# A change to a kernel

A Trainium2 kernel in Tile. Each change is traced through the code before it is run; then its result is given, and at the end why.

## The inputs

The reference program's inputs, by name, type and shape:

~~~text
L0_attn_inputs: float32 [8, 512, 128]
L0_attn_wq0: float32 [128, 128]
L0_attn_wq1: float32 [128, 128]
L0_attn_wk0: float32 [128, 128]
L0_attn_wk1: float32 [128, 128]
L0_attn_wv: float32 [128, 128]
L0_attn_wo: float32 [128, 128]
L0_attn_l0: float32 [8]
L0_attn_l1: float32 [8]
L0_attn_l2: float32 [8]
L0_attn_l3: float32 [8]
L0_attn_ln_w: float32 [16, 8]
L0_attn_ln_b: float32 [16, 8]
L0_ffn_gate_w: float32 [128, 4]
L0_ffn_gate_b: float32 [4]
L0_ffn_sw1: float32 [2, 128, 512]
L0_ffn_sb1: float32 [2, 512]
L0_ffn_sw2: float32 [2, 512, 128]
L0_ffn_sb2: float32 [2, 128]
L0_ffn_rw1: float32 [4, 128, 512]
L0_ffn_rb1: float32 [4, 512]
L0_ffn_rw2: float32 [4, 512, 128]
L0_ffn_rb2: float32 [4, 128]
L1_attn_Wq: float32 [128, 128]
L1_attn_bq: float32 [128]
L1_attn_Wk: float32 [128, 128]
L1_attn_bk: float32 [128]
L1_attn_Wv: float32 [128, 128]
L1_attn_bv: float32 [128]
L1_attn_Wo: float32 [128, 128]
L1_attn_bo: float32 [128]
L1_ffn_router_w: float32 [64, 128]
L1_ffn_correction_bias: float32 [64]
L1_ffn_up_w: float32 [64, 128, 64]
L1_ffn_down_w: float32 [64, 64, 128]
L1_ffn_shared_up_w: float32 [128, 256]
L1_ffn_shared_down_w: float32 [256, 128]
L2_attn_ln_w: float32 [128]
L2_attn_ln_b: float32 [128]
L2_attn_Wq: float32 [128, 128]
L2_attn_Wk: float32 [128, 128]
L2_attn_Wv: float32 [128, 256]
L2_attn_conv_q: float32 [128, 4]
L2_attn_conv_k: float32 [128, 4]
L2_attn_conv_v: float32 [256, 4]
L2_attn_Wb: float32 [128, 4]
L2_attn_Wa: float32 [128, 4]
L2_attn_A_log: float32 [4]
L2_attn_dt_bias: float32 [4]
L2_attn_Wg: float32 [128, 256]
L2_attn_norm_w: float32 [64]
L2_attn_Wo: float32 [256, 128]
L2_ffn_gate_w: float32 [128, 8]
L2_ffn_gate_b: float32 [8]
L2_ffn_w1: float32 [8, 128, 512]
L2_ffn_b1: float32 [8, 512]
L2_ffn_w2: float32 [8, 512, 128]
L2_ffn_b2: float32 [8, 128]
L3_attn_Wq: float32 [128, 1024]
L3_attn_Wk: float32 [128, 1024]
L3_attn_Wv: float32 [128, 1024]
L3_attn_Wo: float32 [1024, 128]
L3_attn_bo: float32 [128]
L3_attn_rel_pos_bias: float32 [16, 128]
L3_ffn_w_gate: int32 [384, 128]
L3_ffn_w_up: int32 [384, 128]
L3_ffn_w_down: int32 [128, 384]
~~~

## The kernel

This version passes the check below. Parts that the changes do not touch are left out, as marked.

~~~python
from contextlib import ExitStack
import concourse.bass as bass
import concourse.tile as tile
from concourse import mybir
from concourse.masks import make_identity
from concourse._compat import with_exitstack
F32 = mybir.dt.float32
I32 = mybir.dt.int32
AF = mybir.ActivationFunctionType
ALU = mybir.AluOpType
AX = mybir.AxisListType
B, S, D = 8, 512, 128
P = 128
NT = S // P
H8 = 16
NEG = -3.0e38
def bcast(ap, axis, n):
    ap = ap.unsqueeze(axis)
    shape = list(ap.shape)
    shape[axis] = n
    return ap.to_broadcast(shape)
@with_exitstack
def tile_kernel(ctx: ExitStack, tc: tile.TileContext, w: dict, out: bass.AP):
    nc = tc.nc
    V, G, A, T = nc.vector, nc.gpsimd, nc.scalar, nc.tensor
    const = ctx.enter_context(tc.tile_pool(name="const", bufs=1))
    xpool = ctx.enter_context(tc.tile_pool(name="xpool", bufs=1))
    wk = None
    sm = ctx.enter_context(tc.tile_pool(name="sm", bufs=4))
    fw = None
    keep = ctx.enter_context(tc.tile_pool(name="keep", bufs=1, space=bass.MemoryType.DRAM))
    shared = {}
    psS = psT = psA = None
    Ttag = "T"
    def psum_pools(lx, n, shared=False):
        nonlocal psS, psT, psA, Ttag
        pool = lambda k, bufs: lx.enter_context(tc.tile_pool(name=f"ps{k}{n}", bufs=bufs, space=bass.MemoryType.PSUM))
        psS = pool("S", 6 if shared else 4)
        psT, Ttag = (psS, "S") if shared else (pool("T", 2), "T")
        psA = pool("A", 2)
    xs = []
    for b in range(B):
        x = xpool.tile([P, NT, D], F32, tag=f"x{b}", name=f"x{b}")
        nc.sync.dma_start(x, w["L0_attn_inputs"][b].rearrange("(t p) d -> p t d", p=P))
        xs.append(x)
    ident = const.tile([P, P], F32, name="ident")
    make_identity(nc, ident)
# ... lines 48 to 51 left out
    G.affine_select(out=lower, in_=lower, compare_op=ALU.is_gt, fill=0.0, base=0,
                    pattern=[[1, 8], [-1, 8]], channel_multiplier=0)
    blk = const.tile([P, 4], F32, name="blk")
    G.memset(blk, 1.0)
    G.affine_select(out=blk, in_=blk, compare_op=ALU.is_ge, fill=0.0, base=0, pattern=[[-32, 4]], channel_multiplier=1)
    G.affine_select(out=blk, in_=blk, compare_op=ALU.is_ge, fill=0.0, base=31, pattern=[[32, 4]], channel_multiplier=-1)
    n_evac = [0]
    def evac(dst, src):
        n_evac[0] += 1
        if n_evac[0] % 2:
            A.copy(dst, src)
        else:
            V.tensor_copy(dst, src)
    def mm(out_, lhsT, rhs, start=True, stop=True):
        T.matmul(out_, lhsT, rhs, start=start, stop=stop)
    def row_bcast(pool, src, n, name):
        t = pool.tile([P, n], F32, name=name)
        nc.sync.dma_start(t, src.partition_broadcast(P))
        return t
    def rsqrt(dst, src, scale, eps):
# ... lines 72 to 74 left out
        V.tensor_scalar(x, src, scale, eps, ALU.mult, ALU.add)
        V.tensor_scalar(dst.bitcast(I32), x.bitcast(I32), 1, None, ALU.logical_shift_right)
        V.tensor_scalar(dst.bitcast(I32), dst.bitcast(I32), -1, 0x5F3759DF, ALU.mult, ALU.add)
        for _ in range(3):
# ... lines 79 to 81 left out
    def layernorm(src, name, tag="xn", bufs=None):
        st = sm.tile([P, NT, 6], F32, tag="lnst", name=f"st{name}")
        mv = sm.tile([P, NT, 2], F32, tag="lnmv", name=f"mv{name}")
        rs = sm.tile([P, NT], F32, tag="lnrs", name=f"rs{name}")
        for t in range(NT):
            V.bn_stats(st[:, t, :], src[:, t, :])
            V.bn_aggr(mv[:, t, :], st[:, t, :])
        rsqrt(rs, mv[:, :, 1], 1.0, 1e-5)
        xn = wk.tile([P, NT, D], F32, tag=tag, name=f"{tag}{name}", bufs=bufs)
        for t in range(NT):
            V.tensor_scalar(xn[:, t, :], src[:, t, :], mv[:, t, 0:1], rs[:, t : t + 1], ALU.subtract, ALU.mult)
        return xn
    def transposed(src, tag, name, pool=None, bufs=None):
        pt = psT.tile([P, S], F32, tag=Ttag, name=f"pt{name}")
        for t in range(NT):
            T.transpose(pt[:, t * P : (t + 1) * P], src[:, t, :], ident)
        dst = (pool or wk).tile([P, S], F32, tag=tag, name=name, bufs=bufs)
        evac(dst, pt)
        return dst
    def top(k, wts, E, name, first=None):
        gt = sm.tile([P, NT, E, E], F32, tag="rk1", name=f"gt{name}", bufs=2)
        eq = sm.tile([P, NT, E, E], F32, tag="rk2", name=f"eq{name}", bufs=2)
# ... lines 104 to 108 left out
        rank = sm.tile([P, NT, E], F32, tag="rank", name=f"rank{name}", bufs=2)
        V.tensor_reduce(rank, gt, AX.X, ALU.add)
        if first is not None:
            V.tensor_scalar(first, rank, 0.5, None, ALU.is_lt)
        V.tensor_scalar(rank, rank, k - 0.5, None, ALU.is_lt)
        return rank
    def softmax_gate(xnT, gw, gb, E, name):
        pl = psT.tile([P, S], F32, tag=Ttag, name=f"pl{name}")
        for t in range(NT):
            mm(pl[:, t * E : (t + 1) * E], xnT[:, t * P : (t + 1) * P], gw)
        lg = sm.tile([P, NT, E], F32, tag="lg", name=f"lg{name}", bufs=2)
        V.tensor_tensor(lg, pl[:, 0 : NT * E].rearrange("p (t e) -> p t e", e=E), bcast(gb, 1, NT), ALU.add)
        m = sm.tile([P, NT], F32, tag="lgm", name=f"lgm{name}", bufs=2)
        V.tensor_reduce(m, lg, AX.X, ALU.max)
        V.tensor_tensor(lg, lg, bcast(m, 2, E), ALU.subtract)
        A.activation(lg, lg, AF.Exp)
        V.tensor_reduce(m, lg, AX.X, ALU.add)
        V.reciprocal(m, m)
        V.tensor_tensor(lg, lg, bcast(m, 2, E), ALU.mult)
        return lg
    def weights_T(wts, E, name):
        pt = psT.tile([P, S], F32, tag=Ttag, name=f"pw{name}")
        for t in range(NT):
            T.transpose(pt[0:E, t * P : (t + 1) * P], wts[:, t, :], ident)
# ... lines 133 to 157 stand in the diff
        t = pool.tile([P, H8, 32], F32, name=name)
        G.memset(t, 0.0)
        G.tensor_copy(t[:, :, 0:8], raw.rearrange("p (h k) -> p h k", k=8))
        return t
    def columns(pool, parts, n, name):
        raw = wk.tile([P, D], F32, tag="raw", name=f"raw{name}")
        at = 0
        for src, k in parts:
            nc.sync.dma_start(raw[at : at + k, :], src)
            at += k
        pt = psT.tile([P, S], F32, tag=Ttag, name=f"ptc{name}")
        T.transpose(pt[:, 0:n], raw[0:n, :], ident[0:n, 0:n])
        dst = pool.tile([P, n], F32, name=name)
        evac(dst, pt[:, 0:n])
        return dst
    def loaded(pool, shape, src, name, tag=None):
        t = pool.tile(shape, F32, name=name, tag=tag or name)
        nc.sync.dma_start(t, src)
        return t
    def values(xnT, wv, name, bias=None):
        v = wk.tile([P, NT, S], F32, tag="v", name=f"v{name}", bufs=1)
        for t in range(NT):
            pv = psS.tile([P, S], F32, tag="S", name=f"pv{name}_{t}")
            mm(pv, xnT[:, t * P : (t + 1) * P], wv.rearrange("p h k -> p (h k)"))
            if bias is None:
                evac(v[:, t, :], pv)
# ... lines 184 to 198 stand in the diff
            t = fw.tile([P, 2, S], F32, tag="fw", name=f"{name}{e}")
            nc.sync.dma_start(t[:, 0, :], w1[e])
            nc.sync.dma_start(t[:, 1, :].rearrange("p (c o) -> p c o", o=D), w2[e].rearrange("(c p) o -> p c o", p=P))
            tiles.append(t)
        return tiles
    def layer0():
        nonlocal wk
        with ExitStack() as lx:
            lp = lx.enter_context(tc.tile_pool(name="l0", bufs=1))
            psum_pools(lx, 0, shared=True)
            wk = lx.enter_context(tc.tile_pool(name="wk0", bufs=2))
            dram = lx.enter_context(tc.tile_pool(name="dram0", bufs=2, space=bass.MemoryType.DRAM))
            c = dict(lp=lp, dram=dram)
            for n in ("wq0", "wk0", "wq1", "wk1", "wv", "wo"):
                c[n] = loaded(lp, [P, D], w[f"L0_attn_{n}"], f"l0{n}")
            c["gw"] = loaded(lp, [P, 4], w["L0_ffn_gate_w"], "l0gw")
            c["gb"] = row_bcast(lp, w["L0_ffn_gate_b"], 4, "l0gb")
            c["lnw"] = row_bcast(lp, w["L0_attn_ln_w"].rearrange("h k -> (h k)"), D, "l0lnw")
            c["lnb"] = row_bcast(lp, w["L0_attn_ln_b"].rearrange("h k -> (h k)"), D, "l0lnb")
# ... lines 218 to 223 left out
            A.activation(ld, ld, AF.Exp)
# ... lines 225 to 237 left out
            av = psA.tile([P, S], F32, tag="A", name="av0", bufs=1)
# ... lines 239 to 250 left out
            def step(gen, n=1):
                for _ in range(n):
                    next(gen, None)
# ... lines 254 to 257 left out
            with tc.manual_schedule(engines={mybir.EngineType.PE}):
# ... lines 259 to 265 left out
                ffn = ffn0(c)
# ... lines 267 to 270 left out
                for b in range(B):
# ... lines 272 to 287 left out
                    drain(greatest, values, gate, done)
                    done = finish0(b, c)
                drain(ffn, done)
    def score_rows(lp, dram):
        KA, QA = ([[[lp.tile([P, S], F32, name=f"l0{n}A{i}{m}{g}") for g in range(4)] for m in range(2)] for i in range(2)]
                  for n in "kq")
        row = lp.tile([1, H8], F32, name="l0slr")
# ... lines 295 to 333 left out
        at = 0
# ... lines 335 to 343 left out
        xn = layernorm(xs[b], f"0_{b}", bufs=1)
        yield
        xnT = transposed(xn, "xnT", f"xnT0_{b}", bufs=3)
# ... lines 347 to 350 left out
                pp = psS.tile([P, S], F32, tag="S", name=f"p{n}0_{b}_{m}")
# ... lines 352 to 361 left out
        pv = psS.tile([P, S], F32, tag="S", name=f"pv0_{b}")
# ... lines 363 to 375 left out
    def attention0_greatest(b, c):
        KA, QA = c["KA"][b % 2], c["QA"][b % 2]
        mx = {}
        def to_row(i):
            g, m = divmod(i, 2)
            pt = psS.tile([P, S], F32, tag="S", name=f"pmx{b}_{i}")
# ... lines 382 to 388 left out
            mx[i] = sm.tile([P, NT, 4], F32, tag="mx", name=f"mx0_{b}_{i}")
            for qb in range(NT):
                N = (qb + 1) * P
                pss = [psS.tile([P, S], F32, tag="S", name=f"ps0_{b}_{i}_{qb}_{j}") for j in range(4)]
# ... lines 393 to 404 left out
        KA, QA, VT, av = c["KA"][b % 2], c["QA"][b % 2], c["VT"][b % 3], c["av"]
# ... lines 406 to 419 left out
            pt = psS.tile([P, S], F32, tag="S", name=f"pth0_{b}_{i}")
# ... lines 421 to 437 left out
                Pt = [wk.tile([P, 2, S], F32, tag="PT", name=f"PT0_{b}_{i}_{kb}_{k}", bufs=4) for k in range(2)]
                pss = [psS.tile([P, S], F32, tag="S", name=f"pt0_{b}_{i}_{kb}_{j}") for j in range(4)]
# ... lines 440 to 479 left out
        aT = transposed(H2, "hsq", f"aT0_{b}", bufs=1)
        yield
        s_ps = psS.tile([P, S], F32, tag="S", name=f"s0_{b}")
        for t in range(NT):
            mm(s_ps[:, t * P : (t + 1) * P], aT[:, t * P : (t + 1) * P], c["wo"])
        s_sb = wk.tile([P, NT, D], F32, tag="s_sb", name=f"s0sb_{b}", bufs=1)
# ... lines 486 to 489 left out
        pt = psS.tile([P, S], F32, tag="S", name=f"pg0_{b}")
# ... lines 491 to 509 left out
    def ffn0(c):
        N = 24
        C, hs, pos = {}, {}, {}
# ... lines 513 to 515 left out
        def up(b, u):
# ... lines 517 to 521 left out
            ph = psS.tile([P, S], F32, tag="S", name=f"ph0_{b}_{u}")
# ... lines 523 to 528 left out
        def down(b, u):
            e, f = divmod(u, 4)
            if u == 0:
                pos[b] = psA.tile([P, S], F32, tag="O", name=f"po0_{b}", bufs=1)
                mm(pos[b], c["b2"], c["wT"][b], start=True, stop=False)
            mm(pos[b], c["ex"][e][:, 1, f * P : (f + 1) * P], hs.pop((b, u)), start=False, stop=u == N - 1)
            if u == N - 1:
                th = wk.tile([P, S], F32, tag="th", name=f"th0_{b}")
                A.activation(th, pos[b], AF.Tanh, scale=0.5)
                V.scalar_tensor_tensor(th, th, 1.0, pos[b], ALU.add, ALU.mult)
                c["po"][b] = th
        units = [(b, u) for b in range(B) for u in range(N)]
        lag = 2
        for i in range(len(units) + lag):
            if i < len(units):
                up(*units[i])
            if i >= lag:
                down(*units[i - lag])
            yield
    def layer1():
        nonlocal wk
        with ExitStack() as lx:
            lp = lx.enter_context(tc.tile_pool(name="l1", bufs=1))
            psum_pools(lx, 1, shared=True)
            wk = lx.enter_context(tc.tile_pool(name="wk1", bufs=2))
            dram = lx.enter_context(tc.tile_pool(name="dram1", bufs=2, space=bass.MemoryType.DRAM))
            c = dict(lp=lp, dram=dram)
            for n in "qkvo":
                c["w" + n] = loaded(lp, [P, D], w[f"L1_attn_W{n}"], f"l1w{n}")
            c["bo"], c["bv"] = (row_bcast(lp, w[f"L1_attn_b{n}"], D, f"l1b{n}") for n in "ov")
# ... lines 559 to 563 left out
            for i in range(8):
# ... lines 565 to 569 left out
                ex.append(t)
            c["ex"] = ex
            c["su"] = loaded(lp, [P, 2 * P], w["L1_ffn_shared_up_w"], "l1su")
# ... lines 573 to 588 left out
            av = psA.tile([P, S], F32, tag="A", name="av1", bufs=1)
# ... lines 590 to 593 left out
            def step(gen, n=1):
                for _ in range(n):
                    next(gen, None)
            shared["bias"] = position_rows(lp)
            with tc.manual_schedule(engines={mybir.EngineType.PE}):
# ... lines 599 to 606 left out
                ffn = ffn1(c)
                for _ in attention1_greatest(0, c):
                    step(ffn, 2)
                for b in range(B):
                    values = attention1_values(b, c)
                    greatest = attention1_greatest(b + 1, c) if b + 1 < B else selected(c)
                    inputs, routed = (attention1_inputs(b + 2, c), route(b + 2, c)) if b + 2 < B else (iter(()), iter(()))
# ... lines 614 to 631 left out
        xn = layernorm(xs[b], f"1_{b}", bufs=1)
        yield
        xnT = transposed(xn, "xnT", f"xnT1_{b}", bufs=3)
# ... lines 635 to 639 left out
            pp = psS.tile([P, S], F32, tag="S", name=f"p{n}1_{b}")
# ... lines 641 to 649 left out
        pv = psS.tile([P, S], F32, tag="S", name=f"pv1_{b}")
# ... lines 651 to 657 left out
        pm = psS.tile([P, S], F32, tag="S", name=f"pm{b}")
        for t in range(NT):
            mm(pm[:, H8 * t : H8 * (t + 1)], flat["q"][:, t * P : (t + 1) * P], ks[:, 0:H8])
        at = H8 * b
# ... lines 662 to 670 left out
    def attention1_greatest(b, c):
        KA, QA = c["KA"][b % 2], c["QA"][b % 2]
        nm = {}
# ... lines 674 to 677 left out
            pt = psS.tile([P, S], F32, tag="S", name=f"pnm{b}_{g}")
# ... lines 679 to 684 left out
        for g in range(4):
            nm[g] = wk.tile([P, 4, NT], F32, tag="nm", name=f"nm{b}_{g}")
            for qb in range(NT):
                pss = [psS.tile([P, S], F32, tag="S", name=f"ps1_{b}_{g}_{qb}_{j}") for j in range(4)]
                for j in range(4):
                    rows = slice(32 * j, 32 * j + 32)
# ... lines 691 to 697 left out
    def attention1_values(b, c):
        KA, QA, VT, av = c["KA"][b % 2], c["QA"][b % 2], c["VT"][b % 3], c["av"]
        Hh = c["lp"].tile([P, NT, H8, 8], F32, name=f"H1_{b}")
# ... lines 701 to 710 left out
            pt = psS.tile([P, S], F32, tag="S", name=f"pth1_{b}_{g}")
# ... lines 712 to 717 left out
        for g in range(4):
            for kb in range(NT):
                Pt = [wk.tile([P, 2, S], F32, tag="PT", name=f"PT1_{b}_{g}_{kb}_{i}", bufs=4) for i in range(2)]
                pss = [psS.tile([P, S], F32, tag="S", name=f"pt1_{b}_{g}_{kb}_{j}") for j in range(4)]
                for j in range(4):
                    rows = slice(32 * j, 32 * j + 32)
# ... lines 724 to 730 left out
        while later:
            for f in [later.pop(0) for _ in range(len(later))]:
                f()
    def selected(c):
        lp = c["lp"]
# ... lines 736 to 738 left out
        for at in range(0, n, 8):
            V.max(m8, work)
            if n - at < 8:
                V.memset(m8[:, n - at :], NEG)
            V.match_replace(work, m8, work, NEG)
            yield
        V.tensor_scalar(work, work, NEG, None, ALU.is_equal)
        M = lp.tile([P, NT, P], F32, name="M")
        pt = psT.tile([P, S], F32, tag=Ttag, name="ptM")
        for t in range(NT):
            T.transpose(pt[:, t * P : (t + 1) * P], work[:, t * P : (t + 1) * P], ident)
        evac(M, pt.rearrange("p (t c) -> p t c", c=P))
        c["M"] = M
    def outputs1(c):
        aTs = {}
        def first(b):
            Hm = wk.tile([P, NT, H8, 8], F32, tag="h", name=f"Hm{b}", bufs=4)
            G.tensor_tensor(Hm, c["H"][b], bcast(c["M"][:, :, H8 * b : H8 * (b + 1)], 3, 8), ALU.mult)
            aTs[b] = transposed(Hm.rearrange("p t h k -> p t (h k)"), "aT", f"aT1_{b}")
        def second(b):
            s_ps = psS.tile([P, S], F32, tag="S", name=f"s1_{b}")
            for t in range(NT):
                mm(s_ps[:, t * P : (t + 1) * P], aTs[b][:, t * P : (t + 1) * P], c["wo"])
            gt = wk.tile([P, NT, D], F32, tag="gt", name=f"gl1_{b}")
            nc.sync.dma_start(gt, c["gs"][b])
            s_sb = wk.tile([P, NT, D], F32, tag="h", name=f"s1sb_{b}", bufs=4)
            V.tensor_tensor(s_sb, s_ps.rearrange("p (t d) -> p t d", d=D), bcast(c["bo"], 1, NT), ALU.add)
            V.tensor_tensor(s_sb, s_sb, gt, ALU.mult)
            G.tensor_tensor(xs[b], xs[b], s_sb, ALU.add)
        for b in range(B + 1):
            if b < B:
                first(b)
            if b:
                second(b - 1)
    def route(b, c):
        nm = f"1_{b}"
        xnT, cb = c["xnT"][b], c["cb"]
        pl = psT.tile([P, S], F32, tag=Ttag, name=f"pl{nm}")
        for t in range(NT):
            mm(pl[:, t * 64 : (t + 1) * 64], xnT[:, t * P : (t + 1) * P], c["rw"])
        sc = wk.tile([P, NT, 64], F32, tag="sc", name=f"sc{nm}", bufs=1)
        A.activation(sc, pl[:, 0 : NT * 64].rearrange("p (t e) -> p t e", e=64), AF.Tanh, scale=0.5)
        V.tensor_scalar(sc, sc, 0.5, 0.5, ALU.mult, ALU.add)
# ... lines 782 to 785 left out
        m1 = sm.tile([P, NT * 8], F32, tag="m1", name=f"m1{nm}", bufs=2)
        m2 = sm.tile([P, NT * 8], F32, tag="m2", name=f"m2{nm}", bufs=2)
        cnt = sm.tile([P, NT * 8], F32, tag="cnt", name=f"cnt{nm}", bufs=2)
# ... lines 789 to 822 left out
    def ffn1(c):
        N = 34
        C, hs, pos = {}, {}, {}
# ... lines 826 to 836 left out
        def up(b, u):
            if u % 2 == 0:
                weights(b, u + 2)
            ph = psS.tile([P, S], F32, tag="S", name=f"ph1_{b}_{u}")
            mm(ph, next(iter(maps(b, u))), c["xnT"][b])
# ... lines 842 to 847 left out
        def down(b, u):
            if u == 0:
                pos[b] = psA.tile([P, S], F32, tag="O", name=f"po1_{b}", bufs=1)
            mm(pos[b], tuple(maps(b, u))[1], hs.pop((b, u)), start=u == 0, stop=u == N - 1)
            if u == N - 1:
                th = wk.tile([P, S], F32, tag="th", name=f"th1_{b}", bufs=1)
# ... lines 854 to 856 left out
        def gate(b, th):
            pt = psS.tile([P, S], F32, tag="S", name=f"pg1_{b}")
# ... lines 859 to 864 left out
            c["gs"].append(gd)
        units = [(b, u) for b in range(B) for u in range(N)]
        lag = 2
        for i in range(len(units) + lag):
            if i < len(units):
                up(*units[i])
            if i >= lag:
                b, u = units[i - lag]
                th = down(b, u)
                if u == N - 1:
                    ended = (b, th)
                if u == 2 and b or i == len(units) + lag - 1:
                    gate(*ended)
            yield
    CAP = int(1.25 * B * S / 8)
    def layer2():
        nonlocal wk, fw
        with ExitStack() as lx:
            lp = lx.enter_context(tc.tile_pool(name="l2", bufs=1))
            psum_pools(lx, 2, shared=True)
            fw = lx.enter_context(tc.tile_pool(name="fw2", bufs=3))
            wk = lx.enter_context(tc.tile_pool(name="wk2", bufs=1))
            dram = lx.enter_context(tc.tile_pool(name="dram2", bufs=1, space=bass.MemoryType.DRAM))
            c = dict(lp=lp, dram=dram, units={})
            c["xn_d"] = dram.tile([B * S, D], F32, name="l2xn_d")
# ... lines 890 to 893 left out
            c["gw"] = loaded(lp, [P, 8], w["L2_ffn_gate_w"], "l2gw")
            c["gb"] = row_bcast(lp, w["L2_ffn_gate_b"], 8, "l2gb")
            def step(gen, n=1):
                for _ in range(n):
                    next(gen, None)
            def drain(*gens):
                for gen in gens:
                    for _ in gen:
                        pass
            with tc.manual_schedule(engines={mybir.EngineType.PE}):
# ... lines 904 to 907 left out
                with tc.tile_pool(name="route2", bufs=1) as rp:
# ... lines 909 to 916 left out
                with tc.tile_pool(name="ex2", bufs=1) as ep:
# ... lines 918 to 920 left out
                    N = 2 * NT
# ... lines 922 to 941 left out
        lp = c["lp"]
# ... lines 943 to 978 left out
        lp = c["lp"]
        wc = lp.tile([P, 4, S], F32, name="l2wc")
        for i, (n, k) in enumerate((("k", 0), ("q", 0), ("v", 0), ("v", 1))):
            raw = wk.tile([P, D], F32, tag="th", name=f"l2raw{i}", bufs=2)
# ... lines 983 to 985 left out
            pt = psS.tile([P, S], F32, tag="S", name=f"ptw{i}")
# ... lines 987 to 990 left out
            pt = psS.tile([P, S], F32, tag="S", name=f"ptv{i}")
# ... lines 992 to 999 left out
        wo = loaded(lp, [P, 2, D], w["L2_attn_Wo"].rearrange("(c p) o -> p c o", p=P), "l2wo")
# ... lines 1001 to 1014 left out
        lp = c["lp"]
        c["rs2"] = lp.tile([P, B, NT], F32, name="rs2")
        c["lg"] = lp.tile([P, B * NT, 8], F32, name="l2lg")
        pl = psA.tile([P, S], F32, tag="A", name="pl2", bufs=1)
# ... lines 1019 to 1040 left out
                pt = psS.tile([P, S], F32, tag="S", name=f"pxn2_{b}")
                for t in range(NT):
                    T.transpose(pt[:, t * P : (t + 1) * P], xn[:, t, :], ident)
                xnT = wk.tile([P, S], F32, tag="th", name=f"xnT2_{b}", bufs=2)
# ... lines 1045 to 1051 left out
        N = B * NT
# ... lines 1053 to 1055 left out
        G.iota(iota, pattern=[[1, n40]], base=0, channel_multiplier=0, allow_small_or_imprecise_dtypes=True)
        base = tile_("base", 8)
        G.iota(base, pattern=[[CAP, 8]], base=-8 * CAP - 1, channel_multiplier=0, allow_small_or_imprecise_dtypes=True)
        token = tile_("token", N)
        G.iota(token, pattern=[[P, N]], base=0, channel_multiplier=1, allow_small_or_imprecise_dtypes=True)
# ... lines 1061 to 1088 left out
        pt = psS.tile([P, S], F32, tag="S", name="prk2")
# ... lines 1090 to 1103 left out
        keep, row = b_, a
# ... lines 1105 to 1108 left out
        c["row"] = c["lp"].tile([P, 2, N], I32, name="l2row")
        c["wt"] = c["lp"].tile([P, 2, N], F32, name="l2wt2")
# ... lines 1111 to 1116 left out
            V.tensor_scalar(c["row"][:, i, :], m, 8.0 * CAP + 0.25, None, ALU.add)
            V.tensor_tensor(tmp, wts, first, ALU.mult)
            V.tensor_reduce(c["wt"][:, i, :], tmp, AX.X, ALU.add)
# ... lines 1120 to 1129 left out
        pr = psA.tile([P, S], F32, tag="O", name="pr2", bufs=1)
# ... lines 1131 to 1156 left out
        lp = c["lp"]
# ... lines 1158 to 1174 left out
            pt = [psS.tile([P, S], F32, tag="S", name=f"pxin{e}_{i}") for i in range(2)]
# ... lines 1176 to 1187 left out
                    ph = psS.tile([P, S], F32, tag="S", name=f"ph2_{e}_{f}_{i}")
# ... lines 1189 to 1197 left out
                pe = psS.tile([P, S], F32, tag="S", name=f"pe2_{e}_{first}")
# ... lines 1199 to 1240 left out
        nm = f"2_{u}"
# ... lines 1242 to 1250 left out
        pt = psS.tile([P, S], F32, tag="S", name=f"pnT{nm}")
# ... lines 1252 to 1263 left out
        rows = lambda ch, back: nb[back][:, ch, :]
        pb = psS.tile([P, S], F32, tag="S", name=f"pba{nm}")
# ... lines 1266 to 1271 left out
            pp = psS.tile([P, S], F32, tag="S", name=f"py{nm}_{ch}")
            for back in range(4):
                mm(pp, rows(ch, back), c["wc"][:, 3 - back, :], start=back == 0, stop=back == 3)
            th = wk.tile([P, S], F32, tag="th", name=f"thy{nm}_{ch}", bufs=2)
# ... lines 1276 to 1317 left out
        nm = f"2_{u}"
# ... lines 1319 to 1323 left out
            pp = psS.tile([P, 4, 4, 32], F32, tag="S", name=f"p{n}{nm}")
# ... lines 1325 to 1339 left out
        for _ in range(3):
# ... lines 1341 to 1350 left out
            pp = psS.tile([P, 16, 32], F32, tag="S", name=f"pY{nm}_{n}")
# ... lines 1352 to 1357 left out
            pp = psS.tile([P, 16, 32], F32, tag="S", name=f"pU{nm}_{n}")
# ... lines 1359 to 1374 left out
        A.activation(y, y, AF.Exp, scale=-1.0)
# ... lines 1376 to 1392 left out
        pt = psS.tile([P, S], F32, tag="S", name=f"pgw{u}")
# ... lines 1394 to 1401 left out
        pd = psS.tile([P, S], F32, tag="S", name=f"pd{u}")
# ... lines 1403 to 1407 left out
    def delta_scan(u, c):
# ... lines 1409 to 1413 left out
        for ch in range(4):
            nm = f"2_{u}_{ch}"
            st, Vb = c["st"], r["Vb"][:, ch]
            pk = psA.tile([P, 4, 64], F32, tag="A", name=f"pk{nm}", bufs=1)
# ... lines 1418 to 1439 left out
            po = psS.tile([P, 4, 64], F32, tag="S", name=f"po{nm}")
# ... lines 1441 to 1445 left out
    def delta_output(u, c):
# ... lines 1447 to 1456 left out
        xn = wk.tile([P, 4, D], F32, tag="xnU", name=f"xnr{nm}", bufs=2)
# ... lines 1458 to 1462 left out
        for k in range(2):
            pg = psS.tile([P, S], F32, tag="S", name=f"pg{nm}_{k}")
            mm(pg, c["g"][:, k * P : (k + 1) * P], r["n0"].rearrange("p c i -> p (c i)"))
            th = wk.tile([P, S], F32, tag="th", name=f"thg{nm}_{k}", bufs=2)
# ... lines 1467 to 1471 left out
            for ch in range(4):
                T.transpose(pt[:, ch].rearrange("p s i -> p (s i)"), o[:, ch, 2 * k : 2 * k + 2, :].rearrange("p h k -> p (h k)"), ident)
            x = wk.tile([P, 4, 4, 32], F32, tag="oT", name=f"oT{nm}_{k}", bufs=2)
            V.tensor_tensor(x.rearrange("p s c i -> p c s i"), pt, gg, ALU.mult)
            oT.append(x)
            yield
        s_ps = psS.tile([P, S], F32, tag="S", name=f"s{nm}")
        for s in range(4):
            for k in range(2):
                mm(s_ps[:, s * P : (s + 1) * P], oT[k][:, s].rearrange("p c i -> p (c i)"), c["o"][:, k, :], start=k == 0, stop=k == 1)
        s_sb = wk.tile([P, 4, D], F32, tag="s", name=f"s_sb{nm}", bufs=2)
        V.tensor_tensor(s_sb, s_ps.rearrange("p (s d) -> p s d", d=D), xn, ALU.add)
        nc.sync.dma_start(c["s_d"][u], s_sb.rearrange("p s d -> p (s d)"))
        r["s"] = True
        yield
    def layer3():
# ... lines 1488 to 1506 stand in the diff
        raw = pool.tile([H8, P], F32, name="l3rel")
        nc.sync.dma_start(raw, w["L3_attn_rel_pos_bias"])
        V.memset(row, NEG)
        V.tensor_scalar(row[:, S - P : S], raw, 1.0 / 64.0, None, ALU.mult)
        V.tensor_copy(row[:, 0 : S - P], row[:, S - P : S - P + 1].to_broadcast([H8, S - P]))
        flat = keep.tile([H8, P * n], F32, name="l3flat")
        nc.sync.dma_start(flat.rearrange("h (p n) -> h p n", n=n), bcast(row, 1, P))
        return flat
    def position_bias(pool, flat):
        n = S + P
        bias = pool.tile([P, H8, S], F32, name="l3bias")
        skewed = flat[:, 0 : P * (n - 1)].rearrange("h (p n) -> p h n", n=n - 1)
        nc.sync.dma_start(bias, skewed[:, :, P - 1 : P - 1 + S])
        return bias
    def dequantised(pool, src, name):
        raw = pool.tile([P, 3, P], I32, tag="rawi", name=f"rawi{name}")
        if src.shape[0] == P:
            nc.sync.dma_start(raw, src.rearrange("o (c p) -> o c p", p=P))
        else:
            nc.sync.dma_start(raw, src.rearrange("(c p) d -> p c d", p=P))
        f = pool.tile([P, 3, P], F32, tag="rawf", name=f"rawf{name}")
        V.tensor_copy(f, raw)
        V.tensor_scalar(f, f, 1.0 / 127.0, None, ALU.mult)
        pt = psT.tile([P, S], F32, tag=Ttag, name=f"pti{name}")
        for k in range(3):
            T.transpose(pt[:, k * P : (k + 1) * P], f[:, k, :], ident)
# ... lines 1533 to 1617 stand in the diff
    import concourse.bacc as _bacc
    import concourse.tile as _tile
# ... lines 1620 to 1623 left out
    for name, a in inputs.items():
# ... lines 1625 to 1632 left out
~~~

## The check

Each version is built for the chip and then run in the instruction-level simulator with its race detector on. The run must end, and the outputs must be finite and agree with the reference within bounds. A version can fail by a data race, a semaphore race, a deadlock, NaN or inf, wrong values, a read of memory that it has not written, or a refusal by the build. The simulator fills memory that was never written with NaN and refuses most reads of bytes that still belong to an earlier tile. Tile gives a tile its slot at its first write; tiles of one tag take their slots in the order in which the code first writes them, while other ready work may be reordered; a deadlock over slots is found when the kernel is built. The race detector takes semaphore waits and drains, with what follows from them, as order. Queue order serves between TensorE's matmuls and transposes, except in the row-tile case below; on another engine it does not order a compute instruction's write after an earlier compute instruction's read, whatever the distance. It also counts as data races, when nothing orders them, two engines on one PSUM bank and 32-partition quadrant, reads included; two matmuls from different row tiles of one tiling mode into one bank and quadrant; and two Pool instructions in which different Q7 cores both read or both write the same 16 partitions, the cores being counted from each operand's start partition. A wait on an engine's compute instruction covers its earlier compute instructions. Most reads of SBUF or PSUM bytes last written under another tensor's name are refused, padding included.

## Change 1, to the kernel above

~~~diff
--- before.py
+++ after.py
@@ -133,25 +133,6 @@
         wT = wk.tile([64, S], F32, tag="wT", name=f"wT{name}")
         evac(wT[0:E, :], pt[0:E, :])
         return wT[0:E, :]
-    def gated(b, po, s_ps, name, s_bias=None, s_add=None):
-        s_sb = s_add
-        if s_add is None:
-            s_sb = wk.tile([P, NT, D], F32, tag="s_sb", name=f"s{name}")
-        s3 = s_ps.rearrange("p (t d) -> p t d", d=D)
-        if s_bias is not None:
-            V.tensor_tensor(s_sb, s3, bcast(s_bias, 1, NT), ALU.add)
-        elif s_add is not None:
-            V.tensor_tensor(s_sb, s3, s_add, ALU.add)
-        else:
-            evac(s_sb, s3)
-        th = wk.tile([P, S], F32, tag="th", name=f"th{name}")
-        A.activation(th, po, AF.Tanh, scale=0.5)
-        V.scalar_tensor_tensor(th, th, 1.0, po, ALU.add, ALU.mult)
-        pt = psT.tile([P, S], F32, tag=Ttag, name=f"pg{name}")
-        for t in range(NT):
-            T.transpose(pt[:, t * P : (t + 1) * P], th[:, t * P : (t + 1) * P], ident)
-        V.scalar_tensor_tensor(s_sb, pt.rearrange("p (t d) -> p t d", d=D), 0.5, s_sb, ALU.mult, ALU.mult)
-        G.tensor_tensor(xs[b], xs[b], s_sb, ALU.add)
     def padded(pool, src, name):
         raw = wk.tile([P, D], F32, tag="raw", name=f"raw{name}")
         nc.sync.dma_start(raw, src)
@@ -184,15 +165,6 @@
             else:
                 V.tensor_tensor(v[:, t, :], pv, bias, ALU.add)
         return v
-    def weighted_values(pool, av, Pt, v, col, width, row, qb, nk, name):
-        pt = psT.tile([P, S], F32, tag=Ttag, name=f"ptp{name}")
-        for kb in range(nk):
-            T.transpose(pt[:, kb * P : (kb + 1) * P], Pt[:, kb * P : (kb + 1) * P], ident)
-        PT = pool.tile([P, S], F32, tag="PT", name=f"PT{name}", bufs=4)
-        evac(PT[:, : nk * P], pt[:, : nk * P])
-        for kb in range(nk):
-            mm(av[row : row + width, qb * P : (qb + 1) * P], v[:, kb, col : col + width],
-               PT[:, kb * P : (kb + 1) * P], start=kb == 0, stop=kb == nk - 1)
     def ffn_weights(w1, w2, n, name):
         tiles = []
         for e in range(n):
@@ -1488,19 +1460,155 @@
         nonlocal wk
         with ExitStack() as lx:
             lp = lx.enter_context(tc.tile_pool(name="l3", bufs=1))
-            psum_pools(lx, 3)
+            psum_pools(lx, 3, shared=True)
             wk = lx.enter_context(tc.tile_pool(name="wk3", bufs=2))
-            wq, wkk, wv = (loaded(lp, [P, 1024], w[f"L3_attn_W{n}"], f"l3w{n}") for n in "qkv")
-            wo = loaded(lp, [P, 8, D], w["L3_attn_Wo"].rearrange("(g p) o -> p g o", p=P), "l3wo")
-            bias = position_bias(lp, shared["bias"])
-            bo = row_bcast(lp, w["L3_attn_bo"], D, "l3bo")
-            gT, uT, dT = (dequantised(lp, w[f"L3_ffn_w_{n}"], n) for n in ("gate", "up", "down"))
-            for b in range(B):
-                xn = layernorm(xs[b], f"3_{b}")
-                xnT = transposed(xn, "xnT", f"xnT3_{b}")
-                s_ps = attention3(b, xnT, lp, wq, wkk, wv, wo, bias)
-                po = ffn3(b, xnT, gT, uT, dT)
-                gated(b, po, s_ps, f"3_{b}", s_bias=bo)
+            c = dict(lp=lp, xnT={}, v={}, qk={}, P={}, PT={}, th={}, s={})
+            for n in "vqk":
+                c["w" + n] = loaded(lp, [P, 1024], w[f"L3_attn_W{n}"], f"l3w{n}")
+            c["bias"] = position_bias(lp, shared["bias"])
+            c["wo"] = loaded(lp, [P, 8, D], w["L3_attn_Wo"].rearrange("(g p) o -> p g o", p=P), "l3wo")
+            G.tensor_scalar(c["wq"], c["wq"], 1.0 / 64.0, 0.0, ALU.mult, ALU.add)
+            c["bo"] = row_bcast(lp, w["L3_attn_bo"], D, "l3bo")
+            c["gT"], c["uT"], c["dT"] = (dequantised(lp, w[f"L3_ffn_w_{n}"], n) for n in ("gate", "up", "down"))
+            def step(gen, n=1):
+                for _ in range(n):
+                    next(gen, None)
+            groups = [(b, g) for b in range(B) for g in range(8)]
+            stages = ((5, transposed3), (6, summed3))
+            with tc.manual_schedule(engines={mybir.EngineType.PE}):
+                inputs = inputs3(0, c)
+                for _ in inputs:
+                    pass
+                for n in "qk":
+                    project3(n, *groups[0], c)
+                ffn, done = iter(()), iter(())
+                for r in range(4 * len(groups) + 9):
+                    i, new = r % 4, r // 4
+                    if new < len(groups):
+                        b, g = groups[new]
+                        if g == 0 and i == 0:
+                            inputs = inputs3(b + 1, c) if b + 1 < B else iter(())
+                            ffn = ffn3(b, c)
+                        scores3(b, g, i, c)
+                    for lag, stage in stages:
+                        if 0 <= r - lag < 4 * len(groups):
+                            stage(*groups[(r - lag) // 4], (r - lag) % 4, c)
+                    at = r - 12
+                    if at >= 0 and at % 4 == 0 and at // 4 < len(groups):
+                        projected3(*groups[at // 4], c)
+                        if groups[at // 4][1] == 7:
+                            done = finish3(groups[at // 4][0], c)
+                    if i < 2 and new + 1 < len(groups):
+                        project3("qk"[i], *groups[new + 1], c)
+                    elif i == 2:
+                        step(ffn)
+                    else:
+                        step(inputs, 2)
+                    step(done)
+                for gen in (ffn, done):
+                    for _ in gen:
+                        pass
+    def inputs3(b, c):
+        xn = layernorm(xs[b], f"3_{b}", bufs=1)
+        yield
+        yield
+        c["xnT"][b] = transposed(xn, "xnT", f"xnT3_{b}")
+        yield
+        v = c["v"][b] = wk.tile([P, NT, 1024], F32, tag="v3", name=f"v3_{b}")
+        for t in range(NT):
+            for i in range(2):
+                pv = psS.tile([P, S], F32, tag="S", name=f"pv3_{b}_{t}_{i}")
+                mm(pv, c["xnT"][b][:, t * P : (t + 1) * P], c["wv"][:, i * S : (i + 1) * S])
+                evac(v[:, t, i * S : (i + 1) * S], pv)
+                yield
+    def project3(n, b, g, c):
+        pp = psS.tile([P, S], F32, tag="S", name=f"p{n}3_{b}_{g}")
+        mm(pp, c["w" + n][:, g * P : (g + 1) * P], c["xnT"][b])
+        t = c["qk"][n, b, g] = wk.tile([P, S], F32, tag=f"{n}T", name=f"{n}T3_{b}_{g}")
+        evac(t, pp)
+    def scores3(b, g, qb, c):
+        N = (qb + 1) * P
+        nm = f"3_{b}_{g}_{qb}"
+        if qb == 0:
+            for j in range(2):
+                c["P"][b, g, j] = wk.tile([P, 10 * P], F32, tag="P", name=f"P3_{b}_{g}_{j}", bufs=6)
+        at = qb * (qb + 1) // 2 * P
+        Ps = [c["P"][b, g, j][:, at : at + N] for j in range(2)]
+        mx = sm.tile([P, 2], F32, tag="mx", name=f"mx{nm}")
+        l = sm.tile([P, 2], F32, tag="l", name=f"l{nm}")
+        qT, kT = (c["qk"][n, b, g] for n in "qk")
+        pss = [psS.tile([P, S], F32, tag="S", name=f"ps{nm}_{j}") for j in range(2)]
+        for j in range(2):
+            rows = slice(64 * j, 64 * j + 64)
+            mm(pss[j][:, :N], qT[rows, qb * P : (qb + 1) * P], kT[rows, :N])
+        for j in range(2):
+            V.tensor_tensor_reduce(Ps[j], pss[j][:, :N], c["bias"][:, 2 * g + j, (3 - qb) * P :], 1.0, NEG,
+                                   ALU.add, ALU.max, mx[:, j : j + 1])
+        V.tensor_scalar(mx, mx, -1.0, None, ALU.mult)
+        for j in range(2):
+            A.activation(Ps[j], Ps[j], AF.Exp, bias=mx[:, j : j + 1], accum_out=l[:, j : j + 1])
+        V.reciprocal(l, l)
+        for j in range(2):
+            G.tensor_scalar(Ps[j], Ps[j], l[:, j : j + 1], 1.0, ALU.mult, ALU.mult)
+    def transposed3(b, g, kb, c):
+        for j in range(2):
+            Pt = c["P"][b, g, j]
+            pt = psS.tile([P, S], F32, tag="S", name=f"ptp3_{b}_{g}_{kb}_{j}")
+            for qb in range(kb, NT):
+                at = (qb * (qb + 1) // 2 + kb) * P
+                T.transpose(pt[:, qb * P : (qb + 1) * P], Pt[:, at : at + P], ident)
+            x = c["PT"][b, g, j] = wk.tile([P, S], F32, tag="PT", name=f"PT3_{b}_{g}_{kb}_{j}", bufs=4)
+            evac(x[:, kb * P :], pt[:, kb * P :])
+    def summed3(b, g, kb, c):
+        if kb == 0:
+            c["av"] = psA.tile([P, S], F32, tag="A", name=f"av3_{b}_{g}", bufs=1)
+        for j in range(2):
+            at = slice(kb * P, S)
+            h = 2 * g + j
+            mm(c["av"][64 * j : 64 * j + 64, at], c["v"][b][:, kb, 64 * h : 64 * h + 64], c["PT"][b, g, j][:, at],
+               start=kb == 0, stop=kb == NT - 1)
+        if kb == NT - 1:
+            x = c["aT"] = wk.tile([P, S], F32, tag="aT", name=f"aT3_{b}_{g}")
+            evac(x, c["av"])
+    def projected3(b, g, c):
+        if g == 0:
+            c["s"][b] = psA.tile([P, S], F32, tag="O", name=f"s3_{b}", bufs=1)
+        for t in range(NT):
+            mm(c["s"][b][:, t * P : (t + 1) * P], c["aT"][:, t * P : (t + 1) * P], c["wo"][:, g, :],
+               start=g == 0 and t == 0, stop=g == 7)
+        if g == 7:
+            s_sb = c["s"][b, "sb"] = wk.tile([P, NT, D], F32, tag="s_sb", name=f"s3sb_{b}")
+            V.tensor_tensor(s_sb, c["s"][b].rearrange("p (t d) -> p t d", d=D), bcast(c["bo"], 1, NT), ALU.add)
+    def ffn3(b, c):
+        xnT = c["xnT"][b]
+        hs = []
+        for k in range(3):
+            pg = psS.tile([P, S], F32, tag="S", name=f"pg3_{b}_{k}")
+            mm(pg, c["gT"][:, k, :], xnT)
+            pu = psS.tile([P, S], F32, tag="S", name=f"pu3_{b}_{k}")
+            mm(pu, c["uT"][:, k, :], xnT)
+            h = wk.tile([P, S], F32, tag="h", name=f"h3_{b}_{k}", bufs=3)
+            A.activation(h, pg, AF.Tanh, scale=0.5)
+            V.scalar_tensor_tensor(h, h, 1.0, pg, ALU.add, ALU.mult)
+            V.scalar_tensor_tensor(h, pu, 0.5, h, ALU.mult, ALU.mult)
+            hs.append(h)
+            yield
+        po = psS.tile([P, S], F32, tag="S", name=f"po3_{b}")
+        for k in range(3):
+            mm(po, c["dT"][:, k, :], hs[k], start=k == 0, stop=k == 2)
+        th = c["th"][b] = wk.tile([P, S], F32, tag="th", name=f"th3_{b}")
+        A.activation(th, po, AF.Tanh, scale=0.5)
+        V.scalar_tensor_tensor(th, th, 1.0, po, ALU.add, ALU.mult)
+        yield
+    def finish3(b, c):
+        pt = psS.tile([P, S], F32, tag="S", name=f"pgt3_{b}")
+        for t in range(NT):
+            T.transpose(pt[:, t * P : (t + 1) * P], c["th"][b][:, t * P : (t + 1) * P], ident)
+        s_sb = c["s"][b, "sb"]
+        V.scalar_tensor_tensor(s_sb, pt.rearrange("p (t d) -> p t d", d=D), 0.5, s_sb, ALU.mult, ALU.mult)
+        G.tensor_tensor(xs[b], xs[b], s_sb, ALU.add)
+        nc.sync.dma_start(out[b].rearrange("(t p) d -> p t d", p=P), xs[b])
+        yield
     def position_rows(pool):
         n = S + P
         row = pool.tile([H8, n], F32, name="l3row")
@@ -1533,85 +1641,11 @@
         dst = pool.tile([P, 3, P], F32, name=f"l3{name}")
         evac(dst, pt[:, 0 : 3 * P].rearrange("p (c o) -> p c o", o=P))
         return dst
-    def attention3(b, xnT, lp, wq, wkk, wv, wo, bias):
-        v = lp.tile([P, NT, 1024], F32, tag="v3", name=f"v3_{b}")
-        for t in range(NT):
-            for i in range(2):
-                pv = psS.tile([P, S], F32, tag="S", name=f"pv3_{b}_{t}_{i}")
-                mm(pv, xnT[:, t * P : (t + 1) * P], wv[:, i * S : (i + 1) * S])
-                evac(v[:, t, i * S : (i + 1) * S], pv)
-        aT = lp.tile([P, 8, S], F32, tag="aT3", name=f"aT3_{b}")
-        waiting = []
-        def scores(g, qb, qT, kT, av):
-            N = (qb + 1) * P
-            nm = f"3_{b}_{g}_{qb}"
-            mx = sm.tile([P, 2], F32, tag="mx", name=f"mx{nm}")
-            l = sm.tile([P, 2], F32, tag="l", name=f"l{nm}")
-            Ps = []
-            for j in range(2):
-                ps = psS.tile([P, S], F32, tag="S", name=f"ps{nm}_{j}")
-                mm(ps[:, :N], qT[64 * j : 64 * j + 64, qb * P : (qb + 1) * P], kT[64 * j : 64 * j + 64, :N])
-                Pt = wk.tile([P, S], F32, tag="P", name=f"P{nm}_{j}", bufs=6)
-                V.tensor_tensor_reduce(Pt[:, :N], ps[:, :N], bias[:, 2 * g + j, (3 - qb) * P :], 1.0, NEG,
-                                       ALU.add, ALU.max, mx[:, j : j + 1])
-                Ps.append(Pt)
-            V.tensor_scalar(mx, mx, -1.0, None, ALU.mult)
-            for j in range(2):
-                A.activation(Ps[j][:, :N], Ps[j][:, :N], AF.Exp, bias=mx[:, j : j + 1], accum_out=l[:, j : j + 1])
-            V.reciprocal(l, l)
-            for j in range(2):
-                G.tensor_scalar(Ps[j][:, :N], Ps[j][:, :N], l[:, j : j + 1], 1.0, ALU.mult, ALU.mult)
-            def rest():
-                for j in range(2):
-                    weighted_values(lp, av, Ps[j], v, 64 * (2 * g + j), 64, 64 * j, qb, qb + 1, f"{nm}_{j}")
-                if qb == NT - 1:
-                    evac(aT[:, g, :], av)
-            waiting.append(rest)
-            if len(waiting) > 1:
-                waiting.pop(0)()
-        for g in range(8):
-            qk = []
-            for wt, nm in ((wq, "q"), (wkk, "k")):
-                pp = psS.tile([P, S], F32, tag="S", name=f"p{nm}3_{b}_{g}")
-                mm(pp, wt[:, g * P : (g + 1) * P], xnT)
-                t = wk.tile([P, S], F32, tag=f"{nm}T", name=f"{nm}T3_{b}_{g}")
-                if nm == "q":
-                    A.mul(t, pp, 1.0 / 64.0)
-                else:
-                    evac(t, pp)
-                qk.append(t)
-            av = psA.tile([P, S], F32, tag="A", name=f"av3_{b}_{g}")
-            for qb in range(NT):
-                scores(g, qb, qk[0], qk[1], av)
-        waiting.pop(0)()
-        s_ps = psA.tile([P, S], F32, tag="A", name=f"s3_{b}")
-        for t in range(NT):
-            for g in range(8):
-                mm(s_ps[:, t * P : (t + 1) * P], aT[:, g, t * P : (t + 1) * P], wo[:, g, :], start=g == 0, stop=g == 7)
-        return s_ps
-    def ffn3(b, xnT, gT, uT, dT):
-        po = psA.tile([P, S], F32, tag="A", name=f"po3_{b}")
-        hs = []
-        for k in range(3):
-            pg = psS.tile([P, S], F32, tag="S", name=f"pg3_{b}_{k}")
-            mm(pg, gT[:, k, :], xnT)
-            pu = psS.tile([P, S], F32, tag="S", name=f"pu3_{b}_{k}")
-            mm(pu, uT[:, k, :], xnT)
-            h = wk.tile([P, S], F32, tag="h", name=f"h3_{b}_{k}", bufs=3)
-            A.activation(h, pg, AF.Tanh, scale=0.5)
-            V.scalar_tensor_tensor(h, h, 1.0, pg, ALU.add, ALU.mult)
-            V.scalar_tensor_tensor(h, pu, 0.5, h, ALU.mult, ALU.mult)
-            hs.append(h)
-        for k in range(3):
-            mm(po, dT[:, k, :], hs[k], start=k == 0, stop=k == 2)
-        return po
     with tc.tile_pool(name="fw", bufs=8) as fw:
         layer0()
         layer1()
     layer2()
     layer3()
-    for b in range(B):
-        nc.sync.dma_start(out[b].rearrange("(t p) d -> p t d", p=P), xs[b])
 _OUT = (B, S, D)
 def kernel(**inputs):
     import numpy as _np
~~~

### Trace

**Step 1. The hunks in order.**
- Hunk 1 deletes `gated`. It used tags "s_sb" and "th" and the psT tile `pg`.
- Hunk 2 deletes `weighted_values`, with tag "PT" in `pool`.
- Hunk 3 changes layer 3 to `psum_pools(lx, 3, shared=True)` and puts the dict `c`, a PE manual schedule and a loop of rounds `r` in place of the straight loop. It adds `inputs3`, `project3`, `scores3`, `transposed3`, `summed3`, `projected3`, `ffn3` and `finish3`. The store to `out` moves into `finish3`.
- Hunk 4 deletes `attention3`, the old `ffn3` and the final output loop.

**Step 2. Are the deleted helpers still called?** In the new layer 3 neither `gated` nor `weighted_values` appears. Calls in left-out lines cannot be seen, but the printed layers 0 and 1 have their own gate tiles (`pg0_`, `pg1_`). Nothing printed needs the deleted names.

**Step 3. PSUM space.** `psS` has 6 banks for tag "S", and psT aliases it. `psA` has tags "A" and "O", both with `bufs=1`. That is 8 banks of 2 KiB, the whole of PSUM. It fits.

**Step 4. SBUF space.** In wk3, v3 takes 2 × 16 KiB, P takes 6 × 5 KiB, PT 8 KiB, qT and kT 8 KiB, h 6 KiB, xnT, aT, s_sb and th 4 KiB each, and xn 2 KiB: about 102 KiB. In lp, the three weights take 12 KiB, bias 32 KiB, wo 4 KiB, and the small tiles about 8 KiB. With xs at 16 KiB the sum is near 174 KiB plus the small pools, against about 208 KiB. The margin is not narrow.

**Step 5. Scaling wq on Pool.** `G.tensor_scalar(c["wq"], c["wq"], 1.0 / 64.0, 0.0, ...)` has SBUF operands only and runs in place after the load. `project3("q", ...)` reads it afterwards through the tracked tile. Scaling the weight equals scaling q, so the values stay the same.

**Step 6. Scores.** For qb=0, `at`=0 and N=128; for qb=1, `at`=128 and N=256; for qb=3, `at`=768 and N=512, ending at 1280 = 10·P. The bias slice from `(3 - qb) * P` has (qb+1)·128 columns, equal to N. The two K=64 matmuls are in different row tiles, and each has its own tile `pss[j]`, so its own bank. Vector reads come between reuses of a bank. No collision arises here.

**Step 7. Inputs and their lifetimes.** `inputs3(b+1)` is advanced twice per group at i=3. Its third advance does the transpose, and advances 4 to 11 the eight value pieces, so it is complete in group 5. `project3("q", b+1, 0)` comes in group 7. The first write of v(b+1) is at round 32b+7. The last read of v(b-1) is `summed3` of item 32b-1, at round 32b+5, earlier in the PE order. The two v3 slots do not lock.

**Step 8. The P tiles.** P of group n is first written in round 4n. P of group n-3 is last transposed at item 4(n-3)+3, round 4n-4. Six slots hold three groups. In `transposed3`, block (qb, kb) is taken at (qb(qb+1)/2+kb)·128, which matches the packing of step 6.

**Step 9. Which PT tile does `summed3` pick up?** The stages are `((5, transposed3), (6, summed3))`, and the loop calls them in that order within a round. `transposed3` stores under `c["PT"][b, g, j]`, a key without kb. `summed3` reads the same key.
- Round 5: item 0, kb=0. The entry becomes PT3_0_0_0_j, written in columns 0:512. `summed3` has r-6=-1 and is skipped.
- Round 6: `transposed3` runs first for item 1, kb=1. `evac(x[:, kb * P :], pt[:, kb * P :])` writes only columns 128:512 of a new tile, and the entry is replaced by PT3_0_0_1_j. Then `summed3(0, 0, 0)` runs with `at = slice(0, 512)` and takes `c["PT"][0, 0, j][:, 0:512]`. That is the kb=1 tile, whose columns 0:128 have no writer.

Could the kb=0 reference survive somewhere? `summed3` has no other source, and `transposed3` does not delay its assignment. It does not survive.

**Step 10. A middle trip and the last.** In round 7, `transposed3` makes kb=2, writing 256:512, and `summed3` with kb=1 reads 128:512 of it; 128:256 is unwritten. In round 8, kb=2 reads 256:512 of the kb=3 tile, of which only 384:512 is written. In round 9, `transposed3` works on group 1 under another key, so kb=3 reads its proper tile. Three quarters of each group's sums use the wrong tile.

**Step 11. What do the unwritten bytes hold?** The kb=1 tiles take the third and fourth PT slots, not used before in this pool. Columns 0:128 hold either bytes that earlier pools left in this SBUF, which still belong to another tensor and are refused, or bytes never written, filled with NaN. In both cases the first matmul of `summed3` streams bytes of its own tile that nothing has written. The schedule does not matter: no instruction writes those columns before that read.

**Step 12. Accumulation.** In `projected3`, only g=0, t=0 starts; the Trainium skill's PSUM page says this clears the bits of the whole bank over the written quadrants, so, as far as the bits go, t=1 to 3 overwrite and later groups add. In `summed3`, kb=0 covers all 512 columns of its two quadrants. The flags of `summed3` are sound.

**Step 13. The tail.** `projected3` of group 63 is at round 264, the last of `range(265)`. `aT` is replaced at round 4n+13, after its use at 4n+12. `ffn3` ends by group 3 of its batch, before `finish3` reads `th`. The store comes after the update of `xs[b]`. All hold.

**Step 14. Weighing.** The build should find space and no slot cycle: PT has four slots, and a kb=0 tile left without a matmul reader is free after its write. Wrong sums would also follow, but the uninitialised read comes before them, in round 6 of layer 3, on every schedule. The forecast is a refused read of unwritten or foreign bytes in columns 0:128 of PT3_0_0_1_0.

Verdict before the run: it reads memory that it has not written, or goes out of bounds (chance of passing: 3 in 100).

### Result

The version read memory that it had not written, or went out of bounds.

~~~text
RuntimeError: Attempt to read data for sbuf tensor PT3_0_0_1_0_34592 (id: 4339) accessed memory that's potentially conflicting with
  - U2_7_3_34147 (line 1403, id: 4267)
~~~

## Why change 1 failed

Another version passed the same check. Against the failing version (the hunks that bear on the fault; 15 others are left out):

~~~diff
--- before.py
+++ after.py
@@ -1557,7 +1543,7 @@
             for qb in range(kb, NT):
                 at = (qb * (qb + 1) // 2 + kb) * P
                 T.transpose(pt[:, qb * P : (qb + 1) * P], Pt[:, at : at + P], ident)
-            x = c["PT"][b, g, j] = wk.tile([P, S], F32, tag="PT", name=f"PT3_{b}_{g}_{kb}_{j}", bufs=4)
+            x = c["PT"][b, g, j, kb] = wk.tile([P, S], F32, tag="PT", name=f"PT3_{b}_{g}_{kb}_{j}", bufs=4)
             evac(x[:, kb * P :], pt[:, kb * P :])
     def summed3(b, g, kb, c):
         if kb == 0:
@@ -1565,7 +1551,7 @@
         for j in range(2):
             at = slice(kb * P, S)
             h = 2 * g + j
-            mm(c["av"][64 * j : 64 * j + 64, at], c["v"][b][:, kb, 64 * h : 64 * h + 64], c["PT"][b, g, j][:, at],
+            mm(c["av"][64 * j : 64 * j + 64, at], c["v"][b][:, kb, 64 * h : 64 * h + 64], c["PT"][b, g, j, kb][:, at],
                start=kb == 0, stop=kb == NT - 1)
         if kb == NT - 1:
             x = c["aT"] = wk.tile([P, S], F32, tag="aT", name=f"aT3_{b}_{g}")
~~~

The key of the dict loses the index kb. `transposed3` stores its tile with `x = c["PT"][b, g, j] = wk.tile(...)`, and `summed3` reads `c["PT"][b, g, j][:, at]`. The stages `((5, transposed3), (6, summed3))` run in that order within a round.

Round 5 makes the kb=0 tile. Round 6 first replaces the entry by `PT3_0_0_1_0`, where `evac(x[:, kb * P :], pt[:, kb * P :])` fills only columns 128:512. Then `summed3` for kb=0 reads `slice(0, 512)` of that tile. Columns 0:128 have no writer under that name and still belong to layer 2's `U2_7_3`, as the message says. The message names no columns; these follow from the code, since `summed3` is the tile's only printed reader.

The rule that decides is the stated check: most reads of bytes last written under another tensor's name are refused, and this matmul's read is one of them. The repair stores and reads `c["PT"][b, g, j, kb]`. That cures the fault, because each sum gets its own kb tile and reads exactly the columns written. The 15 other hunks are not printed, so nothing is said of them here.

By the code a chip would be harmed too (not run): leftover bytes enter the kb=0 sum, and kb=0, 1 and 2 all multiply the wrong probability block.

The trace in hindsight. Step 9 decided it, by running rounds 5 and 6 in call order and seeing the entry replaced before its reader. Recounted and holding: 102 and 174 KiB, v3 rounds 32b+7 against 32b+5, P round 4n-4, three of four kb wrong, last round 264. The result settles the either/or of step 11: the bytes belonged to an earlier pool's tile, not NaN. It also bears out step 14 that the build finishes first. Step 2 rests partly on left-out lines. The passing version's other hunks are not printed, so its pass does not by itself confirm steps 6 to 8; they rest on the printed code.

To carry over. When a loop is software-pipelined and tiles pass between stages through a dict, check that the key holds every index whose advance replaces an entry before its last reader, by running one round in call order: here a producer called before a consumer one item behind overwrote its entry.
